# Storage of the per-tile window masks in the attention stage of a four-layer conditioned residual kernel

A Trainium2 kernel in raw Bass, reviewed for correctness before it was run.

## The reference

~~~python
import numpy as np
import jax
import jax.numpy as jnp
def _softmax(x, axis=-1):
    return jax.nn.softmax(x, axis=axis)
def _gelu(x):
    return jax.nn.gelu(x, approximate=True)
def _silu(x):
    return jax.nn.silu(x)
def _sigmoid(x):
    return jax.nn.sigmoid(x)
def _layernorm(x, axis=-1, eps=1e-05):
    m = jnp.mean(x, axis=axis, keepdims=True)
    v = jnp.var(x, axis=axis, keepdims=True)
    return (x - m) / jnp.sqrt(v + eps)
def _scatter_add(tgt, idx, src, axis=0):
    return tgt.at[idx].add(src)
def _segment_sum(src, seg, n):
    return jax.ops.segment_sum(src, seg, n)
kernel_name = 'mk_cond_resid_d4_seqx_r8_0c6b38'
def setup_inputs(seed: int=0):
    np.random.seed(seed)
    _w = jnp.asarray
    def _rec_inputs():
        import jax
        import jax.numpy as jnp
        _rk = jax.random.key(seed)
        x = -0.000125 + 0.9999 * jax.random.normal(jax.random.fold_in(_rk, 1), (32, 32, 256), jnp.float32)
        _lenS = 32 - jax.random.randint(jax.random.fold_in(_rk, 7), (32,), 0, max(1, 32 // 4) + 1, jnp.int32)
        _lenS2 = 32 - jax.random.randint(jax.random.fold_in(_rk, 8), (32,), 0, max(1, 32 // 4) + 1, jnp.int32)
        itok_B_0_7 = jax.random.randint(jax.random.fold_in(_rk, 11), (32,), 0, 8, jnp.int32)
        fside_8xS_0 = -0.00162727 + 0.0609077 * jax.random.normal(jax.random.fold_in(_rk, 12), (8, 32), jnp.float32)
        itok_B_1_198 = jax.random.randint(jax.random.fold_in(_rk, 13), (32,), 1, 199, jnp.int32)
        itok_Bx257_0_4111 = jax.random.randint(jax.random.fold_in(_rk, 14), (32, 257), 0, 514, jnp.int32)
        itok_B_37_3939 = jax.random.randint(jax.random.fold_in(_rk, 15), (32,), 37, 3940, jnp.int32)
        itok_B_0_6 = jax.random.randint(jax.random.fold_in(_rk, 16), (32,), 0, 7, jnp.int32)
        return (x, itok_B_0_7, fside_8xS_0, itok_B_1_198, itok_Bx257_0_4111, itok_B_37_3939, itok_B_0_6)
    x, itok_B_0_7, fside_8xS_0, itok_B_1_198, itok_Bx257_0_4111, itok_B_37_3939, itok_B_0_6 = _rec_inputs()
    def _L0_cond_setup():
        import jax, jax.numpy as jnp
        import numpy as np
        B, C, T = (64, 32, 256)
        D, N = (32, 8)
        key = jax.random.key(seed)
        k_x, k_s, k_w, k_b = jax.random.split(key, 4)
        scale = 1.0 / np.sqrt(C)
        x = jax.random.normal(k_x, (B, C, T), dtype=jnp.float32)
        subjects = jax.random.randint(k_s, (B,), 0, N, dtype=jnp.int64)
        weights = jax.random.normal(k_w, (N, C, D), dtype=jnp.float32) * scale
        bias = jax.random.normal(k_b, (N, D), dtype=jnp.float32) * scale
        return {'x': x, 'subjects': subjects, 'weights': weights, 'bias': bias}
    _L0_cond_all = _L0_cond_setup()
    _L0_cond_in = {k: v for k, v in _L0_cond_all.items() if k in ('weights',)}
    del _L0_cond_all
    def _L1_cond_setup():
        import jax, jax.numpy as jnp
        import numpy as np
        B, C, T = (128, 32, 256)
        S, D = (200, 32)
        key = jax.random.key(seed)
        k1, k2, k3 = jax.random.split(key, 3)
        x = jax.random.normal(k1, (B, C, T), dtype=jnp.float32)
        conditions = jax.random.randint(k2, (B,), 0, S, dtype=jnp.int64)
        weights = jax.random.normal(k3, (S, C, D), dtype=jnp.float32) / jnp.sqrt(jnp.float32(C))
        return {'x': x, 'conditions': conditions, 'weights': weights}
    _L1_cond_all = _L1_cond_setup()
    _L1_cond_in = {k: v for k, v in _L1_cond_all.items() if k in ('weights',)}
    del _L1_cond_all
    def _L2_cond_setup():
        import jax, jax.numpy as jnp
        import numpy as np
        H, G, HD = (8, 4, 32)
        GSZ = H // G
        BLOCK = 16
        WINDOW = 128
        SCALE = 256.0 ** (-0.5)
        EPS = 1e-06
        THETA = 10000.0
        B, T, D = (16, 4, 256)
        NBLK = 257
        def _rms(x, scale):
            var = jnp.mean(x * x, axis=-1, keepdims=True)
            return x * jax.lax.rsqrt(var + EPS) * (1.0 + scale)
        def _rope(x, pos):
            half = HD // 2
            inv = 1.0 / THETA ** (jnp.arange(half, dtype=jnp.float32) / half)
            ang = pos[:, :, None].astype(jnp.float32) * inv
            cos = jnp.cos(ang)[:, None, :, :]
            sin = jnp.sin(ang)[:, None, :, :]
            x1, x2 = (x[..., :half], x[..., half:])
            return jnp.concatenate([x1 * cos - x2 * sin, x2 * cos + x1 * sin], axis=-1)
        key = jax.random.key(seed)
        ks = jax.random.split(key, 10)
        inv_d = 1.0 / np.sqrt(D)
        return {'x': jax.random.normal(ks[0], (B, T, D), jnp.float32), 'Wq': jax.random.normal(ks[1], (H * HD, D), jnp.float32) * inv_d, 'Wk': jax.random.normal(ks[2], (G * HD, D), jnp.float32) * inv_d, 'Wv': jax.random.normal(ks[3], (G * HD, D), jnp.float32) * inv_d, 'Wo': jax.random.normal(ks[4], (D, H * HD), jnp.float32) * inv_d, 'q_norm_scale': jax.random.normal(ks[5], (HD,), jnp.float32) * 0.02, 'k_norm_scale': jax.random.normal(ks[6], (HD,), jnp.float32) * 0.02, 'k_blocks': jax.random.normal(ks[7], (B * NBLK, G, BLOCK, HD), jnp.float32), 'v_blocks': jax.random.normal(ks[8], (B * NBLK, G, BLOCK, HD), jnp.float32), 'block_tables': jnp.arange(B * NBLK, dtype=jnp.int32).reshape(B, NBLK), 'kv_lens': jax.random.randint(ks[9], (B,), 0, 512, dtype=jnp.int32)}
    _L2_cond_all = _L2_cond_setup()
    _L2_cond_in = {k: v for k, v in _L2_cond_all.items() if k in ('Wq', 'Wk', 'Wv', 'Wo', 'q_norm_scale', 'k_norm_scale', 'k_blocks', 'v_blocks')}
    del _L2_cond_all
    def _L3_cond_setup():
        import jax, jax.numpy as jnp
        import numpy as np
        B, T, D_IN, D_OUT = (16, 256, 256, 256)
        N_ADAPTERS, RANK = (8, 16)
        key = jax.random.key(seed)
        k_x, k_w, k_a, k_b, k_s, k_idx = jax.random.split(key, 6)
        x = jax.random.normal(k_x, (B, T, D_IN), dtype=jnp.float32)
        W = jax.random.normal(k_w, (D_OUT, D_IN), dtype=jnp.float32) * (1.0 / np.sqrt(D_IN))
        A = jax.random.normal(k_a, (N_ADAPTERS, RANK, D_IN), dtype=jnp.float32) * 0.02
        Bm = jax.random.normal(k_b, (N_ADAPTERS, D_OUT, RANK), dtype=jnp.float32) * 0.02
        scalings = jnp.ones((N_ADAPTERS,), dtype=jnp.float32)
        adapter_idx = jax.random.randint(k_idx, (B,), 0, N_ADAPTERS, dtype=jnp.int32)
        return {'x': x, 'W': W, 'A': A, 'Bm': Bm, 'scalings': scalings, 'adapter_idx': adapter_idx}
    _L3_cond_all = _L3_cond_setup()
    _L3_cond_in = {k: v for k, v in _L3_cond_all.items() if k in ('W', 'A', 'Bm', 'scalings')}
    del _L3_cond_all
    return {'x': x, 'itok_B_0_7': itok_B_0_7, 'fside_8xS_0': fside_8xS_0, 'itok_B_1_198': itok_B_1_198, 'itok_Bx257_0_4111': itok_Bx257_0_4111, 'itok_B_37_3939': itok_B_37_3939, 'itok_B_0_6': itok_B_0_6, 'L0_cond_weights': _L0_cond_in['weights'], 'L1_cond_weights': _L1_cond_in['weights'], 'L2_cond_Wq': _L2_cond_in['Wq'], 'L2_cond_Wk': _L2_cond_in['Wk'], 'L2_cond_Wv': _L2_cond_in['Wv'], 'L2_cond_Wo': _L2_cond_in['Wo'], 'L2_cond_q_norm_scale': _L2_cond_in['q_norm_scale'], 'L2_cond_k_norm_scale': _L2_cond_in['k_norm_scale'], 'L2_cond_k_blocks': _L2_cond_in['k_blocks'], 'L2_cond_v_blocks': _L2_cond_in['v_blocks'], 'L3_cond_W': _L3_cond_in['W'], 'L3_cond_A': _L3_cond_in['A'], 'L3_cond_Bm': _L3_cond_in['Bm'], 'L3_cond_scalings': _L3_cond_in['scalings']}
def reference(x, itok_B_0_7, fside_8xS_0, itok_B_1_198, itok_Bx257_0_4111, itok_B_37_3939, itok_B_0_6, L0_cond_weights, L1_cond_weights, L2_cond_Wq, L2_cond_Wk, L2_cond_Wv, L2_cond_Wo, L2_cond_q_norm_scale, L2_cond_k_norm_scale, L2_cond_k_blocks, L2_cond_v_blocks, L3_cond_W, L3_cond_A, L3_cond_Bm, L3_cond_scalings):
    import jax
    import jax.numpy as jnp
    def _L0_cond_ref(x, subjects, weights, bias):
        import jax, jax.numpy as jnp
        import numpy as np
        B, C, T = (64, 32, 256)
        D, N = (32, 8)
        w = weights[subjects]
        b = bias[subjects]
        out = jnp.einsum('bct,bcd->bdt', x, w)
        out = out + b[:, :, None]
        return out
    def _L1_cond_ref(x, conditions, weights):
        import jax, jax.numpy as jnp
        import numpy as np
        B, C, T = (128, 32, 256)
        S, D = (200, 32)
        w = weights[conditions]
        return jnp.einsum('bct,bcd->bdt', x, w)
    def _L2_cond_ref(x, Wq, Wk, Wv, Wo, q_norm_scale, k_norm_scale, k_blocks, v_blocks, block_tables, kv_lens):
        import jax, jax.numpy as jnp
        import numpy as np
        H, G, HD = (8, 4, 32)
        GSZ = H // G
        BLOCK = 16
        WINDOW = 128
        SCALE = 256.0 ** (-0.5)
        EPS = 1e-06
        THETA = 10000.0
        B, T, D = (16, 4, 256)
        NBLK = 257
        def _rms(x, scale):
            var = jnp.mean(x * x, axis=-1, keepdims=True)
            return x * jax.lax.rsqrt(var + EPS) * (1.0 + scale)
        def _rope(x, pos):
            half = HD // 2
            inv = 1.0 / THETA ** (jnp.arange(half, dtype=jnp.float32) / half)
            ang = pos[:, :, None].astype(jnp.float32) * inv
            cos = jnp.cos(ang)[:, None, :, :]
            sin = jnp.sin(ang)[:, None, :, :]
            x1, x2 = (x[..., :half], x[..., half:])
            return jnp.concatenate([x1 * cos - x2 * sin, x2 * cos + x1 * sin], axis=-1)
        Bx, Tx, _ = x.shape
        q = jnp.einsum('btd,od->bto', x, Wq).reshape(Bx, Tx, H, HD).transpose(0, 2, 1, 3)
        k = jnp.einsum('btd,od->bto', x, Wk).reshape(Bx, Tx, G, HD).transpose(0, 2, 1, 3)
        v = jnp.einsum('btd,od->bto', x, Wv).reshape(Bx, Tx, G, HD).transpose(0, 2, 1, 3)
        q = _rms(q, q_norm_scale)
        k = _rms(k, k_norm_scale)
        pos = kv_lens[:, None] + jnp.arange(Tx, dtype=jnp.int32)
        q = _rope(q, pos)
        k = _rope(k, pos)
        slot = pos // BLOCK
        off = pos % BLOCK
        blk = jnp.take_along_axis(block_tables, slot, axis=1)
        k_blocks = k_blocks.at[blk, :, off, :].set(k.transpose(0, 2, 1, 3))
        v_blocks = v_blocks.at[blk, :, off, :].set(v.transpose(0, 2, 1, 3))
        k_all = k_blocks[block_tables].transpose(0, 2, 1, 3, 4).reshape(Bx, G, -1, HD)
        v_all = v_blocks[block_tables].transpose(0, 2, 1, 3, 4).reshape(Bx, G, -1, HD)
        S = k_all.shape[2]
        qg = q.reshape(Bx, G, GSZ, Tx, HD)
        scores = jnp.einsum('bghtd,bgsd->bghts', qg, k_all) * SCALE
        kpos = jnp.arange(S, dtype=jnp.int32)
        allowed = (kpos[None, None, :] <= pos[:, :, None]) & (kpos[None, None, :] > pos[:, :, None] - WINDOW)
        scores = jnp.where(allowed[:, None, None, :, :], scores, -jnp.inf)
        p = jax.nn.softmax(scores, axis=-1)
        o = jnp.einsum('bghts,bgsd->bghtd', p, v_all).reshape(Bx, H, Tx, HD)
        o = o.transpose(0, 2, 1, 3).reshape(Bx, Tx, H * HD)
        return jnp.einsum('bto,do->btd', o, Wo)
    def _L3_cond_ref(x, W, A, Bm, scalings, adapter_idx):
        import jax, jax.numpy as jnp
        import numpy as np
        B, T, D_IN, D_OUT = (16, 256, 256, 256)
        N_ADAPTERS, RANK = (8, 16)
        H = jnp.einsum('btd,od->bto', x, W)
        A_b = A[adapter_idx]
        B_b = Bm[adapter_idx]
        s_b = scalings[adapter_idx]
        xa = jnp.einsum('btd,brd->btr', x, A_b)
        delta = jnp.einsum('btr,bor->bto', xa, B_b)
        delta = jax.lax.stop_gradient(delta * s_b[:, None, None])
        return H + delta
    x = x + _L0_cond_ref(x, itok_B_0_7, L0_cond_weights, fside_8xS_0)
    x = x + _L1_cond_ref(x, itok_B_1_198, L1_cond_weights)
    x = x + _L2_cond_ref(x, L2_cond_Wq, L2_cond_Wk, L2_cond_Wv, L2_cond_Wo, L2_cond_q_norm_scale, L2_cond_k_norm_scale, L2_cond_k_blocks, L2_cond_v_blocks, itok_Bx257_0_4111, itok_B_37_3939)
    x = x + _L3_cond_ref(x, L3_cond_W, L3_cond_A, L3_cond_Bm, L3_cond_scalings, itok_B_0_6)
    return x
_drawn_inputs = setup_inputs
def setup_inputs(seed=0):
    import zlib
    import numpy as np
    out = dict(_drawn_inputs(seed))
    spreads = {'L3_cond_scalings': (1.0, 0.6)}
    factors = {'L2_cond_Wk': 55.244,
     'L2_cond_q_norm_scale': 8.0,
     'L2_cond_k_norm_scale': 200.0,
     'L2_cond_k_blocks': 4.217,
     'L3_cond_A': 3.13,
     'L3_cond_Bm': 3.16}
    for name, (base, spread) in spreads.items():
        noise = np.random.default_rng([zlib.crc32(name.encode()), seed]).standard_normal(out[name].shape)
        drawn = base * np.exp(spread * noise) if base else spread * noise
        out[name] = jnp.asarray(drawn.astype(out[name].dtype))
    for name, factor in factors.items():
        out[name] = (out[name] * factor).astype(out[name].dtype)
    return out
~~~

## The kernel before

This version failed with a data race:

~~~text
RaceCondition: Single-core race (core 0)
WRITE(VT) without proper synchronization with prior op READ(VT) that updates s_mask to 64, but this WRITE only waited on s_mask >= 0. The prior op is SDMA packets on HWDGE queue of SP (qSPDynamicHW) engines 0,1,2,3,4,5,6,7,8,9,10,11,12,13,14,15 (#16 on engine 0).
Prior Instruction I-69 :  SP DMACopy out=[dt.bfloat16@masks_set+540672:[[5632, 32], [704, 8], [1, 176]]] in=[dt.bfloat16@VT_set:[[11264, 32], [176, 8], [1, 176]]] queue=qSPDynamicHW mode=Copy oob_is_err=True cce_op=AluOpType.bypass single_packet=False ant_dge_precooked=False  update:S[s_mask]+=16
Current Instruction I-375 : ACT Activation wait:S[p_t1]>=1 out=[dt.float32@VT_set:[[5632, 128], [176, 32], [1, 11]]] in=[dt.float32@bank2_set:[[512, 128], [1, 352]], 0, 1, 0] func=ActivationFunctionType.Copy  update:S[a_t1]++1
~~~

Parts that the change does not touch are left out, as marked.

~~~python
import concourse.bass as bass
from concourse import mybir
from contextlib import ExitStack
import numpy as np
B, T, D = 32, 32, 256
TOK = B * T
NT = TOK // 128
BT = 128 // T
S0, S1 = 8, 200
H, G, HD = 8, 4, 32
BLK, WIN, NBLK = 16, 128, 257
NPOOL = 16 * NBLK
NSLOT = (WIN - 1 + T + BLK - 2) // BLK + 1
NKEY = NSLOT * BLK
HK = NKEY // 2
RT = 3
RP = [112, 112, 128]
RO = [0, 112, 224]
NR = B * NSLOT
NA, RANK = 8, 16
SCALE = 256.0 ** -0.5
EPS = 1e-6
BIG = float(2.0 ** 100)
MAGIC = 1.5 * 2.0 ** 23
TWO_PI_HI = 6.28125
TWO_PI_LO = float(2 * np.pi - 6.28125)
PI_SAFE = 3.1415925
COLS_A = [("batch_in_tile", BT), ("channel", 1), ("read_batch", RT * B), ("slot", RT),
          ("write_batch", B), ("half", 1), ("offset", 8), ("code", 1), ("adapter", 1),
          ("index", 1), ("inv_freq", 16), ("half_sign", 32), ("subject", 2), ("same_channel", 32)]
COLS_B = [("ident", 128), ("iota", 128), ("later", 128), ("distance", NKEY)]
def columns(table):
    at, out = 0, {}
    for name, n in table:
        out[name] = (at, at + n)
        at += n
    return out, at
AT_A, WA = columns(COLS_A)
AT_B, WB = columns(COLS_B)
def constants():
    p = np.arange(128)
    v = {}
    v["batch_in_tile"] = (p[:, None] // T == np.arange(BT)[None]).astype(np.float32)
    v["channel"] = (p % 32)[:, None]
    row = np.array(RO)[None] + p[:, None]
    rb = row // NSLOT
    v["read_batch"] = (rb[:, :, None] == np.arange(B)[None, None]).reshape(128, -1)
    v["slot"] = row % NSLOT
    wb = (p % 64) // 2
    v["write_batch"] = wb[:, None] == np.arange(B)[None]
    v["half"] = (p % 2)[:, None]
    v["offset"] = 2 * np.arange(8)[None] + (p // 64)[:, None]
    v["code"] = ((p // T) * 2 + (p % T) // 16)[:, None]
    v["adapter"] = (p // RANK)[:, None]
    v["index"] = p[:, None]
    inv = 1.0 / np.float32(10000.0) ** (np.arange(16, dtype=np.float32) / np.float32(16))
    v["inv_freq"] = np.repeat(inv[None].astype(np.float32), 128, 0)
    v["half_sign"] = np.repeat(np.where(np.arange(32) < 16, 1.0, -1.0)[None], 128, 0)
    v["subject"] = p[:, None] // 32 + 4 * np.arange(2)[None]
    v["same_channel"] = (p[:, None] % 32) == np.arange(32)[None]
    v["ident"] = p[:, None] == p[None]
    v["iota"] = np.repeat(p[None], 128, 0)
    v["later"] = (p[None] > p[:, None]) & (p[None] // 64 == p[:, None] // 64)
    c = np.arange(NKEY)
    v["distance"] = (c % NSLOT * BLK + c // NSLOT)[None] - (p % T)[:, None]
    a = np.concatenate([v[n].astype(np.float32) for n, _ in COLS_A], 1)
    b = np.concatenate([v[n].astype(np.float32) for n, _ in COLS_B], 1)
    return np.ascontiguousarray(a), np.ascontiguousarray(b)
def build(nc, x, index_rows, fside, table, w0, w1, wqkvT_in, woT_in, norm_scales, kblocks, vblocks, w3T_in,
          aT_in, bT_in, scaling_rows, const_a, const_b, out):
    f32, bf16, i32 = mybir.dt.float32, mybir.dt.bfloat16, mybir.dt.int32
    ALU, ACT, AX = mybir.AluOpType, mybir.ActivationFunctionType, mybir.AxisListType
    x_rows = x.rearrange("(n b) t d -> (b t) n d", b=BT)
    out_rows = out.rearrange("(n b) t d -> (b t) n d", b=BT)
    w1_rows = w1.rearrange("s c d -> (s c) d")
    k_rows = kblocks.rearrange("n g o d -> n (g o d)")
    v_rows = vblocks.rearrange("n g o d -> n (g o d)")
    ctx = ExitStack()
    with ctx:
        def sb(name, shape, dt=f32):
            return ctx.enter_context(nc.sbuf_tensor(name, shape, dt))
        def sem(name):
            return ctx.enter_context(nc.semaphore(name))
        ca = sb("ca", [128, WA])
        cb = sb("cb", [128, WB])
        def A_(name):
            return ca[:, AT_A[name][0]:AT_A[name][1]]
        def B_(name):
            return cb[:, AT_B[name][0]:AT_B[name][1]]
        ident = B_("ident")
        vec_i = sb("vec_i", [128, 4, B], i32)
        vec = sb("vec", [128, 4, B])
        tokv = sb("tokv", [128, 4, NT])
        idx1f = sb("idx1f", [128, NT])
        idx1 = sb("idx1", [128, NT], i32)
        rkv = sb("rkv", [128, 4, RT])
        rblk_i = sb("rblk_i", [128, RT], i32)
        rblk = sb("rblk", [128, RT])
        wtmp = sb("wtmp", [128, B])
        wkv = sb("wkv", [128, 8])
        wtab = sb("wtab", [128, 4])
        wrap = sb("wrap", [128, 8])
        wblk = sb("wblk", [128, 8])
        wlive = sb("wlive", [128, 8])
        dead = sb("dead", [128, 8])
        hot = sb("hot", [S0, B])
        bias_all = sb("bias_all", [128, NT, BT])
        bias = sb("bias", [128, NT])
        tok = sb("tok", [128, 6, NT])
        pos = sb("pos", [128, 2 * NT])
        nscale = sb("nscale", [128, 2, HD])
        nsign = sb("nsign", [128, 2, HD])
        rope_c = sb("rope_c", [128, 2 * NT, HD])
        rope_s = sb("rope_s", [128, 2 * NT, HD])
        mid = sb("mid", [128, 4, NT])
        wg = sb("wg", [128, NT, 32])
        trig = sb("trig", [128, 2, 2 * NT, 16])
        kept = sb("kept", [128, NR])
        fside_sb = sb("fside_sb", [S0, BT, HD])
        scal = sb("scal", [128, 1])
        amask = sb("amask", [128, B])
        w0_sb = sb("w0_sb", [128, 2, 32])
        subj = sb("subj", [128, 2, B])
        xs = sb("xs", [128, NT, D])
        kz = sb("kz", [128, RT, BLK * 128])
        early = kz[:, :, :].rearrange("p j n -> p (j n)")
        bd = early[:, 0:2048].rearrange("p (m n q) -> p m n q", m=2, n=NT)
        wqkvT = sb("wqkvT", [128, 2, 512])
        w3T = sb("w3T", [128, 2, D])
        abT = sb("abT", [128, 512])
        sq_a = sb("sq_a", [128, NT // 2, 384])
        ra = sb("ra", [128, 2, 12, HD])
        rb = sb("rb", [128, 2, 12, HD])
        ss = sb("ss", [128, 3, NT, 12])
        eps = sb("eps", [128, 1])
        strip = sb("strip", [128, 34])
        qr = sb("qr", [128, NT, D])
        new = sb("new", [128, 8, 2, 128])
        kraw = sb("kraw", [128, RT, BLK * 128])
        vraw = sb("vraw", [128, RT, BLK * 128])
        keep = sb("keep", [128, RT, BLK])
        OH = sb("OH", [128, NT, NR])
        KT = sb("KT", [128, B, NKEY])
        VT = sb("VT", [128, B, NKEY])
        kt = KT[:, :, :].rearrange("p b c -> p (b c)")
        xT = kt[:, 0:2048].rearrange("p (c t) -> p c t", c=2)
        xTo = kt[:, 2048:4096].rearrange("p (c o b i) -> p c o b i", c=2, o=BLK, b=B)
        perm = kt[:, 4096:5120].rearrange("p (n q) -> p n q", n=NT)
        sq_b = kt[:, 4096:4096 + NT // 2 * 384].rearrange("p (n q) -> p n q", n=NT // 2)
        def squares(n, count):
            return (sq_a, sq_b)[n // (NT // 2)][:, n % (NT // 2):n % (NT // 2) + count, :]
        vflat = VT[:, :, :].rearrange("p b c -> p (b c)")
        seen = kt[:, 0:4 * NBLK].bitcast(i32).rearrange("p (j n) -> p j n", j=4)
        iota = kt[:, 4 * NBLK:5 * NBLK]
        found = kt[:, 5 * NBLK:6 * NBLK]
        tile_masks = vflat[:, 0:NT * NKEY // 2].bitcast(bf16).rearrange("p (n c) -> p n c", n=NT)
        wrow = vflat[:, 1024:2048]
        eq = vflat[:, 2048:3072]
        rrow = vflat[:, 3456:3456 + NR]
        rtmp = eq[:, 0:RT * B].rearrange("p (j b) -> p j b", j=RT)
        pick4 = eq[:, 512:640].rearrange("p (v n b) -> p v n b", v=4, b=BT)
        pick0 = vflat[:, 3584:5632].rearrange("p (k n) -> p k n", k=2)
        turn = vflat[:, 3840:4352].rearrange("p (k n i) -> p k n i", k=2, n=2 * NT)
        red = vflat[:, 4352:4864].rearrange("p (k n i) -> p k n i", k=2, n=2 * NT)
        ang = vflat[:, 4864:5120].rearrange("p (n i) -> p n i", n=2 * NT)
        vz, kzc = kz, vraw
        NP = 4
        masks = sb("masks", [128, B, NKEY], bf16)
        P = early[:, 0:NP * 2 * NKEY].rearrange("p (k g c) -> p k g c", k=NP, g=2)
        kflat = kraw[:, :, :].rearrange("p j n -> p (j n)")
        def carve(at, n):
            return kflat[:, at:at + n], at + n
        PT_, at = carve(0, 2 * 512)
        PT = PT_.rearrange("p (k x n) -> p k x n", k=2, x=2)
        NV = 6
        V2_, at = carve(at, NV * 256)
        V2 = V2_.rearrange("p (k n) -> p k n", k=NV)
        QT_, at = carve(at, B * 2 * T)
        QT = QT_.rearrange("p (b q) -> p b q", b=B)
        woT_, at = carve(at, 2 * D)
        woT = woT_.rearrange("p (h o) -> p h o", h=2)
        x3T_, at = carve(at, 256)
        x3T = x3T_.rearrange("p (c t) -> p c t", c=2)
        xam, at = carve(at, 128)
        oT_, at = carve(at, 256)
        oT = oT_.rearrange("p (h t) -> p h t", h=2)
        nmax = sb("nmax", [128, B, 2])
        rsum = sb("rsum", [128, B, 2])
        rinv = sb("rinv", [128, B, 2])
        low = [ctx.enter_context(nc.psum_tensor(f"bank{i}", [128, 512], f32)) for i in range(3)]
        wide = ctx.enter_context(nc.psum_tensor("bank34", [128, 2, 512], f32))
        high = [ctx.enter_context(nc.psum_tensor(f"bank{i}", [128, 512], f32)) for i in range(5, 8)]
        bank = low + [wide[:, 0, :], wide[:, 1, :]] + high
        s_vec = sem("s_vec")
        s_ca = sem("s_ca")
        s_cb = sem("s_cb")
        s_x = [sem("s_x0"), sem("s_x1")]
        s_w0 = sem("s_w0")
        s_small = sem("s_small")
        s_wqkv = sem("s_wqkv")
        s_w3 = sem("s_w3")
        s_g1 = sem("s_g1")
        s_tab = sem("s_tab")
        s_mask = sem("s_mask")
        s_k = [sem(f"s_k{j}") for j in range(RT)]
        s_v = [sem(f"s_v{j}") for j in range(RT)]
        s_out = sem("s_out")
        v_idx1 = sem("v_idx1")
        v_pick0 = sem("v_pick0")
        v_rblk = sem("v_rblk")
        g_iota = sem("g_iota")
        v_hot = sem("v_hot")
        v_column = sem("v_column")
        a_perm = sem("a_perm")
        v_bd = sem("v_bd")
        v_angles = sem("v_angles")
        v_mask = sem("v_mask")
        v_blk = sem("v_blk")
        v_oh = sem("v_oh")
        v_keep = sem("v_keep")
        v_x1 = sem("v_x1")
        v_x2 = sem("v_x2")
        v_zread = sem("v_zread")
        v_sums = sem("v_sums")
        v_mid = sem("v_mid")
        g_mask = sem("g_mask")
        v_rope = sem("v_rope")
        v_max = sem("v_max")
        v_v2 = sem("v_v2")
        v_rinv = sem("v_rinv")
        v_x3 = sem("v_x3")
        v_xam = sem("v_xam")
        v_fin = sem("v_fin")
        v_chain = sem("v_chain")
        g_ones = sem("g_ones")
        p_hit = sem("p_hit")
        p_keep = sem("p_keep")
        v_kept = sem("v_kept")
        s_wo = sem("s_wo")
        v_zk = sem("v_zk")
        g_zv = sem("g_zv")
        g_norm = sem("g_norm")
        a_ot = sem("a_ot")
        a_x3t = sem("a_x3t")
        a_trig = sem("a_trig")
        a_wrow = sem("a_wrow")
        a_xt = sem("a_xt")
        a_sq = sem("a_sq")
        a_root = sem("a_root")
        a_z = sem("a_z")
        a_dist = sem("a_dist")
        a_qt = sem("a_qt")
        a_t1 = sem("a_t1")
        a_exp = sem("a_exp")
        a_pt = sem("a_pt")
        p_pick = sem("p_pick")
        p_bias = sem("p_bias")
        p_l0 = sem("p_l0")
        p_l1 = sem("p_l1")
        p_xt = sem("p_xt")
        p_idx = sem("p_idx")
        p_z = sem("p_z")
        p_qt = sem("p_qt")
        p_t1 = sem("p_t1")
        p_s = sem("p_s")
        p_v2 = sem("p_v2")
        p_pt = sem("p_pt")
        p_o = sem("p_o")
        p_y = sem("p_y")
        p_x3t = sem("p_x3t")
        p_xa = sem("p_xa")
        p_h = sem("p_h")
        PICK_BANK = [0, 1]
        WROW_BANK, RROW_BANK = [5, 6], 7
        L0_BANK = [3, 4]
        L1_BANK = [5, 6]
        XT_BANK = [7, 2]
        Z_BANK = [4, 5, 6]
        QT_BANK = [0, 1]
        T1_BANK = [2, 3, 7, 4, 5, 6]
        S_BANK = [0, 1, 2]
        V2_BANK, O_BANK, TAIL_BANK = 5, 6, 7
        def tail_bank(n):
            return bank[TAIL_BANK if n < NT - 1 else S_BANK[1]]
        def adapter_bank(n):
            return bank[TAIL_BANK if n < NT - 1 else S_BANK[0]]
        NT1 = 2 * BLK
        KEEP_AT = 2
        def t1_dst(k):
            return (VT if k < BLK else KT)[:, :, NSLOT * (k % BLK):NSLOT * (k % BLK) + NSLOT]
        def t1_src(k):
            return bank[T1_BANK[k % 6]][:, 0:NR].rearrange("p (b s) -> p b s", b=B)
        def clear_args(dst, raw, j):
            r = RP[j]
            return (dst[0:r, j, :].rearrange("p (o g d) -> p g o d", g=G, o=BLK),
                    raw[0:r, j, :].rearrange("p (g o d) -> p g o d", g=G, o=BLK),
                    keep[0:r, j, :].unsqueeze(1).unsqueeze(3).broadcast_to([r, G, BLK, HD]))
        def seen_rows(eng, j, p, b, slots):
            eng.dma_start(seen[p:p + len(b) * slots, j, :],
                          table[b.start:b.stop, :].unsqueeze(1).broadcast_to([len(b), slots, NBLK])).then_inc(s_tab, 16)
        block = ctx.enter_context(nc.Block())
        @block.sync
        def _(sp):
            sp.dma_start(vec_i[:, :, :], index_rows.partition_broadcast(128)).then_inc(s_vec, 16)
            sp.dma_start(ca[:, :], const_a).then_inc(s_ca, 16)
            sp.dma_start(w0_sb[:, :, :], w0.rearrange("(k s) c d -> (s c) k d", k=2)).then_inc(s_w0, 16)
            sp.dma_start(fside_sb[:, :, :], fside.rearrange("s (a d) -> s a d", a=1).broadcast_to([S0, BT, HD]))\
                .then_inc(s_w0, 16)
            sp.dma_start(xs[:, 0:4, :], x_rows[:, 0:4, :]).then_inc(s_x[0], 16)
            sp.dma_start(xs[:, 4:8, :], x_rows[:, 4:8, :]).then_inc(s_x[1], 16)
            sp.dma_start(cb[:, :], const_b).then_inc(s_cb, 16)
            sp.dma_start(wqkvT[:, :, :], wqkvT_in).then_inc(s_wqkv, 16)
            sp.dma_start(nscale[:, :, :], norm_scales.partition_broadcast(128)).then_inc(s_small, 16)
            sp.dma_start(scal[:, :], scaling_rows).then_inc(s_small, 16)
            sp.dma_start(w3T[:, :, :], w3T_in).then_inc(s_w3, 16)
            sp.dma_start(abT[:, 0:256].rearrange("p (c n) -> p c n", c=2), aT_in).then_inc(s_w3, 16)
            sp.dma_start(abT[:, 256:512], bT_in).then_inc(s_w3, 16)
            sp.wait_ge(g_mask, 2)
            for b in range(BT):
                for r in range(BT):
                    sp.dma_start(masks[32 * r:32 * r + 32, :, :].rearrange("p (n b) c -> p n b c", b=BT)[:, :, b, :],
                                 tile_masks[32 * b:32 * b + 32, :, :]).then_inc(s_mask, 16)
            sp.wait_ge(v_zk, RT)
            sp.dma_start(woT[:, :, :], woT_in).then_inc(s_wo, 16)
            for n in range(NT):
                sp.wait_ge(v_fin, n + 1)
                sp.dma_start(out_rows[:, n, :], xs[:, n, :]).then_inc(s_out, 16)
            sp.wait_ge(s_out, 16 * NT)
        @block.gpsimd
        def _(pool):
            pool.memset(eps[:, :], HD * EPS).then_inc(g_ones, 1)
            pool.memset(strip[:, :], 0.0).then_inc(g_ones, 1)
            pool.wait_ge(g_ones, 2)
            pool.memset(strip[0:64, 2:3], 1.0).then_inc(g_ones, 1)
            pool.memset(strip[64:128, 3:4], 1.0).then_inc(g_ones, 1)
            pool.wait_ge(g_ones, 4)
            pool.iota(iota, [[1, NBLK]], base=0, channel_multiplier=0, allow_small_or_imprecise_dtypes=True)\
                .then_inc(g_iota, 1)
            def gather(dst, src, idx, done):
                pool.indirect_dma_start(out=dst, out_offset=None, in_=src,
                                        in_offset=bass.IndirectOffsetOnAxis(ap=idx, axis=0)).then_inc(done, 16)
            pool.wait_ge(v_idx1, 1)
            for n in range(NT):
                gather(wg[:, n, :], w1_rows, idx1[:, n:n + 1], s_g1)
            pool.wait_ge(v_rblk, 1)
            for raw, rows, landed in ((vraw, v_rows, s_v), (kraw, k_rows, s_k)):
                for j in range(RT):
                    gather(raw[0:RP[j], j, :], rows, rblk_i[0:RP[j], j:j + 1], landed[j])
            pool.wait_ge(a_dist, NT)
            for h in range(2):
                half_tiles = tile_masks[:, 4 * h:4 * h + 4, :]
                pool.tensor_scalar(half_tiles, half_tiles, (WIN / 2) ** 2, BIG, ALU.is_gt, ALU.mult).then_inc(g_mask, 1)
            pool.wait_ge(v_keep, RT)
            pool.wait_ge(p_l1, 4)
            for j in range(RT):
                pool.wait_ge(s_v[j], 16)
# ... lines 357 to 366 left out
        def _(act):
# ... lines 368 to 392 left out
            for n in range(NT):
                nc.scalar.activation(tile_masks[:, n, :], B_("distance"), ACT.Square, bias=mid[:, 3, n:n + 1])\
                    .then_inc(a_dist, 1)
            for n in range(NT):
# ... lines 397 to 465 left out
        def _(dve):
            V = nc.vector
# ... lines 468 to 685 left out
            for i in range(B + 8):
                if i < B:
# ... lines 688 to 690 left out
                    for g in range(2):
                        V.tensor_tensor_reduce(P[:, i % NP, g, :], bank[S_BANK[(2 * i + g) % 3]][:, 0:NKEY],
                                               masks[:, i, :], 1.0, BIG, ALU.add, ALU.min,
                                               nmax[:, i, g:g + 1]).then_inc(v_max, 1)
# ... lines 695 to 711 left out
        def _(pe):
            M = nc.tensor.matmul
            X = nc.tensor.transpose
# ... lines 715 to 825 left out
            def scores(b):
                if b >= 1:
                    pe.wait_ge(v_max, 2 * b - 1)
                for g in range(G):
                    last = M(bank[S_BANK[(2 * b + g // 2) % 3]][64 * (g % 2):64 * (g % 2) + 64, 0:NKEY],
                             QT[32 * g:32 * g + 32, b, :], KT[32 * g:32 * g + 32, b, :], start=True, stop=True,
                             tile_position=(32 * g, 64 * (g % 2)))
# ... lines 833 to 906 left out
def kernel(**inputs):
# ... lines 908 to 913 left out
    def give(name, a):
# ... lines 915 to 917 left out
        args.append(nc.dram_tensor(name, a.shape, _mybir.dt.from_np(a.dtype), kind="ExternalInput").ap())
# ... lines 919 to 938 left out
    args.append(nc.dram_tensor("out_0_dram", (B, T, D), _mybir.dt.float32, kind="ExternalOutput").ap())
# ... lines 940 to 943 left out
~~~

## The change

The window masks are built once per token tile by ScalarE and thresholded in place by GpSimd. SP then copies them by DMA into `masks`, where each batch's rows are repeated on all four 32-partition groups. The per-tile masks used to borrow the first columns of `VT`, which the value transposes fill later. This version gives `tile_masks` its own bf16 SBUF tensor, so the value transposes can start without waiting for the mask copies.

~~~diff
--- before.py
+++ after.py
@@ -152,9 +152,9 @@
         vflat = VT[:, :, :].rearrange("p b c -> p (b c)")
         seen = kt[:, 0:4 * NBLK].bitcast(i32).rearrange("p (j n) -> p j n", j=4)
         iota = kt[:, 4 * NBLK:5 * NBLK]
         found = kt[:, 5 * NBLK:6 * NBLK]
-        tile_masks = vflat[:, 0:NT * NKEY // 2].bitcast(bf16).rearrange("p (n c) -> p n c", n=NT)
+        tile_masks = sb("tile_masks", [128, NT, NKEY], bf16)
         wrow = vflat[:, 1024:2048]
         eq = vflat[:, 2048:3072]
         rrow = vflat[:, 3456:3456 + NR]
         rtmp = eq[:, 0:RT * B].rearrange("p (j b) -> p j b", j=RT)
~~~

## The check

The check is the build for the chip, then a run in the instruction-level simulator with its race detector on. The run must end, and the outputs must be finite and agree with the reference within bounds. The ways it can end:

A. it passes
B. a data race: two accesses to the same memory (SBUF, PSUM or DRAM) that nothing orders, a PSUM bank conflict among them
C. a semaphore race: a wait that different increments can meet, or an increment or clear that is not ordered with a wait and can change what the wait sees
D. deadlock or hang: instructions wait on each other for ever, whether the build finds the cycle, the simulator stops, or the run times out
E. NaN or inf turns up in an output or on the way
F. wrong values: finite, but they differ from the reference by more than the check allows
G. a read of memory that was never written or still holds another tile's data, or an access out of bounds
H. the build refuses the kernel: no space, an operand or instruction that the hardware rules do not allow, or a check of the builder such as low-precision accumulation
I. the chip stops the program with an error

## The review, before the run

**The reported race.** `NSLOT` is 173 // 16 + 1 = 11, so `NKEY` is 176 and `NR` is 352. The old view covered fp32 columns 0 to 703 of `VT`. The first value evacuation, `t1_dst(0)`, writes `VT[:, :, 0:11]`, which hits columns 0–10, 176–186, 352–362 and 528–538 of that range. It waited only on `p_t1`, while SP was still reading the range for the copies on `s_mask`. With `tile_masks = sb("tile_masks", [128, NT, NKEY], bf16)` the two share no byte, so the pair is gone for all 16 copies and all 32 transposes.

**Space (the new cost).** The tensor takes 8·176·2 = 2,816 bytes per partition.
- The largest existing tensors, in fp32 words, are `kz`, `kraw` and `vraw` at 6,144 each, and `KT` and `VT` at 5,632 each.
- `OH` and `masks` take 2,816 each, `xs`, `qr` and `new` 2,048 each, and `sq_a` 1,536.
- With all the small tensors the total before was 51,072 words, or 204,288 bytes. Now it is 207,104 bytes.
- Rounding the odd-sized tensors to 32 bytes adds under 200 bytes.
- The Trainium skill's SBUF page leaves about 208 KiB (212,992 bytes) after the descriptor scratch. About 5.7 KB remains.

**Chain on the new buffer.**
- ScalarE writes each of the 8 tiles once and increments `a_dist` to 8.
- GpSimd does `pool.wait_ge(a_dist, NT)`, then thresholds two disjoint halves in place, bringing `g_mask` to 2.
- SP does `sp.wait_ge(g_mask, 2)` before the first copy.
- No later write to `tile_masks` is visible, so the copies may finish late without harm to their source.

**Old neighbours.** `wrow` starts at column 1024, `eq` at 2048, `rrow` at 3456 and `pick0` at 3584. None overlapped columns 0–703, so no other view depended on the old mask location.

**Shapes and layout.** Every use indexes `[p, n, c]`, and the new tensor has that shape and dtype. Each copy is [32, 8, 176] on both sides. Source partition 32b+t, tile n lands at `masks[32r+t, 4n+b]`. The score rows are 64·(g%2) + 32·head + t, so the token index matches on every group. The four values of `b` and four of `r` fill all 32 batches on all 128 partitions, so no part of `masks` is left unwritten.

**Semaphore counts.** There are 16 copies at 16 each, so `s_mask` ends at 256. Among waits on `s_mask`, only one on the full 256 is sound for the reader in `V.tensor_tensor_reduce(..., masks[:, i, :], ...)`. That wait is not in the lines shown.

**Score banks.** Reduction k uses bank k % 3. `scores(b)` writes k = 2b and 2b+1, whose previous users are 2b−3 and 2b−2. `pe.wait_ge(v_max, 2 * b - 1)` covers both.

**Numerics.** The allowed offsets are −127 to 0. A half-integer centre gives 63.5² = 4032.25 inside and 64.5² = 4160.25 outside. In bf16 these become 4032 and 4160, on either side of the threshold 4096. `BIG` = 2^100 is exact in bf16. Moving the buffer changes no value.

**Remaining exposure.** The earlier run stopped at the first value evacuation, so that run did not get through the stages that depend on it. That one write spans the whole width of `VT`, including the regions of `wrow`, `eq`, `rrow`, `turn`, `red` and `ang`. A second unordered neighbour could have been hidden behind the reported one. Those temporaries belong to index, angle and rope work, and the value transposes come well after it in the pipeline. An uncovered pair there looks unlikely, but the waits are not shown.

**Least trusted place.** The ordering between the 16 mask copies and the vector engine's first read of `masks`, because no wait on `s_mask` is visible.

Chances: A 77%, B 11%, C 2%, D 2%, E 1%, F 3%, G 1%, H 2%, I 1%.

Forecast: A.

## The result

The version passed the check. It also gave the right result on a Trainium2 chip.

## Why

**The collision that was removed.** `NSLOT` is 11, so `NKEY` is 176 and a row of `VT` holds 32·176 = 5,632 fp32 words. The old `tile_masks` view took words 0 to 703 of that row, the whole strips of `b` = 0 to 3.

The reported copy writes `masks` at offset 540672 = 96·5632, partition 96, column offset 0. That is `b` = 0, `r` = 3, the fourth of the sixteen copies, which fits "updates s_mask to 64". The racing write starts at word 0 of `VT` and comes from bank 2, so it is `t1_dst(0)`. It waited on `p_t1` and on no value of `s_mask`.

`sp.wait_ge(g_mask, 2)` orders the start of the copies after GpSimd. Nothing ordered their end before ScalarE's write.

**Why the change is enough.** With `tile_masks = sb("tile_masks", [128, NT, NKEY], bf16)` the copies read a tensor that no write through `t1_dst` reaches. The pair needs no wait because it no longer shares a byte. The earlier run failed on this pair. After this one declaration changed, the check passed, and the chip gave the right result.

**Moving the view inside `VT` would not have helped.** The sixteen evacuations with `k < BLK` write 11 columns of each strip, and 16·11 = 176, so together they cover every word of `VT`. The view is 704 contiguous words, four strips long, so at any offset it holds columns that `t1_dst(0)` writes, and the report shows that write waiting on `p_t1` and on no value of `s_mask`. The other sixteen cover `KT` in the same way. These variants were not run.

**The chain on the new tensor.** ScalarE raises `a_dist` to 8. GpSimd waits with `pool.wait_ge(a_dist, NT)`, thresholds two disjoint halves and raises `g_mask` to 2. SP waits for 2 before the first copy. Dropping GpSimd's wait would let it threshold squares not yet written. Lowering SP's wait to 1 would let SP copy tiles 4 to 7 before their threshold. Neither was run.

**Type and layout.** The view was already `[p, n, c]` in bf16, so no use had to change. Leaving out the `bf16` argument would give fp32 from the default of `sb`. The copies into bf16 `masks` would then be casts, and the DMA page of the Trainium skill allows a cast only on the GpSimd path, not from SP. Not run.

**Space.** The tensor adds 8·176·2 = 2,816 bytes per partition. The build accepted it. The review's total of about 207,104 bytes is consistent with that, but the run does not confirm the exact figure.

**Values.** The bytes are the same in a new place. Squares 63.5² and 64.5² round to 4032 and 4160 in bf16, on either side of the threshold 4096.

**The alternative fix.** A ScalarE wait on `s_mask` before the first value evacuation would keep the shared storage. It would have to ask for 16·16 = 256, since all sixteen copies share one semaphore and an intermediate count does not say which have finished. Not run.

**Not settled.** The code that waits on `s_mask` before the vector engine reads `masks` is not printed. The passing check says the detector found no race there, not which line orders it. The same holds for the other temporaries in `VT`, such as `wrow`, `eq` and `ang`, which `t1_dst` also overwrites. No timing is shown, so whether the transposes start earlier is open.

## On a chip

A simulator pass leaves open how the sixteen copies really overlap on a chip: the DMA page of the Trainium skill says a copy's engines finish independently and that copies sharing a semaphore can fill one another's count. Here a Trainium2 run also gave the right result. That supports the values, but it is not proof of every ordering.

## The review in hindsight

The forecast was right. The step that decided it was "the two share no byte, so the pair is gone", together with the byte count for the new tensor, which covered the new cost the change brought in.

One phrase is loose: "all 16 copies and all 32 transposes". Only the sixteen transposes with `k < BLK` go to `VT`. The other sixteen go to `KT` and never met the old mask view. `t1_dst` shows this directly. The slip does not affect the forecast.

The review could also have noted that 16·11 = 176 covers every word of `VT`, which shows that a new offset inside `VT` would still share words with the evacuations. It kept an 11% chance for a data race, with a second unordered neighbour behind the first report and the unseen wait on `s_mask` as its open points. The passing check found no race at either, while the waits themselves are not printed.

## What to carry to other kernels

A buffer that is the source of a DMA stays in use until the DMA has finished reading it, which its full completion count shows, so a view borrowed from a larger tensor needs that read ordered before the owner writes there, for example by a wait on that count. When a race is cured by giving the view its own storage, list every use of the view and every write to the old host tensor to see whether the pair is really gone, then check the bytes per partition, the dtype and the shape against each use. Check the other views of the same host as well, since a race report names one pair.
